# A change to a kernel

A Trainium2 kernel in raw Bass. Each change is traced through the code before it is run; then its result is given, and at the end why.

## The inputs

From the reference program:

~~~python
kernel_name = 'mk_lm_tower_d2_tok_ids256_r4_1a3ced'
~~~

The reference program's inputs, by name, type and shape:

~~~text
x: int32 [8, 512]
L0_tok_emb_byte: float32 [64, 64]
L0_tok_hash_tables: float32 [4, 1024, 64]
L0_tok_Wq: float32 [64, 64]
L0_tok_bq: float32 [64]
L0_tok_conv_w: float32 [64, 1, 4]
L0_tok_conv_b: float32 [64]
L0_tok_Win: float32 [132, 128]
L0_tok_b_in: float32 [128]
L0_tok_Wg: float32 [128, 32]
L0_tok_bg: float32 [32]
L0_tok_Wi: float32 [128, 32]
L0_tok_bi: float32 [32]
L0_tok_Wo: float32 [32, 128]
L0_tok_bo: float32 [128]
L0_tok_ln_g: float32 [128]
L0_tok_ln_b: float32 [128]
L0_tok_mlp_w: float32 [3, 128, 128]
L0_tok_mlp_b: float32 [3, 128]
L0_tok_Wout: float32 [128, 64]
L0_tok_bout: float32 [64]
L0_attn_Wq: float32 [64, 64]
L0_attn_bq: float32 [64]
L0_attn_Wk: float32 [64, 64]
L0_attn_bk: float32 [64]
L0_attn_Wv: float32 [64, 64]
L0_attn_bv: float32 [64]
L0_attn_Wo: float32 [64, 64]
L0_attn_bo: float32 [64]
L0_attn_shift_logits: float32 [4, 4]
L0_attn_alibi_slope: float32 [4]
L0_ffn_W1: float32 [64, 256]
L0_ffn_b1: float32 [256]
L0_ffn_Wg: float32 [256, 8]
L0_ffn_bg: float32 [8]
L0_ffn_Wd: float32 [8, 256, 64]
L0_ffn_bd: float32 [8, 64]
L1_attn_Wqkv: float32 [64, 1536]
L1_attn_bqkv: float32 [1536]
L1_attn_W0: float32 [512, 64]
L1_attn_b0: float32 [64]
L1_ffn_Wq_pk: float32 [64, 512]
L1_ffn_pk_keys: float32 [2, 64, 8, 32]
L1_ffn_Wq: float32 [64, 512]
L1_ffn_keys_table: float32 [32768, 64]
L1_ffn_values_table: float32 [32768, 64]
L1_ffn_Wo: float32 [512, 64]
~~~

## The kernel

This version passes the check below. Parts that the changes do not touch are left out, as marked.

~~~python
from contextlib import ExitStack
import concourse.bass as bass
from concourse import mybir
F32 = mybir.dt.float32
BF16 = mybir.dt.bfloat16
I32 = mybir.dt.int32
U32 = mybir.dt.uint32
ALU = mybir.AluOpType
ACT = mybir.ActivationFunctionType
AX = mybir.AxisListType
P = 128
D = 64
B, T = 8, 512
NTOK = B * T
TT = T // P
EPS = 1e-5
class Steps:
    def __init__(self, eng, sem):
        self.eng, self.sem, self.n = eng, sem, 0
    def did(self, ins):
        ins.then_inc(self.sem, 1)
        self.n += 1
        return self.n
    def wait(self, n=None):
        self.eng.wait_ge(self.sem, self.n if n is None else n)
# ... lines 26 to 29 left out
def held(eng, sem, value, passed):
    eng.wait_ge(sem, value)
    eng.sem_inc(passed, 1)
def bc(ap, axis, n):
    a = ap.unsqueeze(axis)
    shape = list(a.shape)
    shape[axis] = n
    return a.broadcast_to(shape)
# ... lines 38 to 44 left out
def ln_apply(dve, s, xn, x, moments, std):
    s.did(dve.reciprocal(std[:, :], std[:, :]))
    s.wait()
    for t in range(TT):
        ins = dve.tensor_scalar(xn[:, t, :], x[:, t, :], moments[:, t, 0:1], std[:, t:t + 1], ALU.subtract, ALU.mult)
# ... lines 50 to 58 left out
E_TOK, H_TOK, S_TOK, KC, NM, NR = 64, 128, 32, 4, 4, 3
VOCAB, BASE, HASH_MOD = 64, 257, 1024
WINDOWS, MATCH_OFFSETS = (2, 4, 8, 16), (1, 2, 4, 8)
NW, WMAX, CHUNK = len(WINDOWS), 16, 32
# ... lines 63 to 81 left out
def tower_tok(nc, w, x, xpad, h_out):
    with ExitStack() as ctx:
# ... lines 84 to 88 left out
        def sem(name):
            sems.append(ctx.enter_context(nc.semaphore("tok_" + name)))
            return sems[-1]
# ... lines 92 to 116 left out
        ident = sb("ident", [P, P])
# ... lines 118 to 142 left out
        with nc.Block() as block:
# ... lines 144 to 152 left out
            def _(pool):
                pool.iota(vocab_id_i[:, :], [[0, 1]], base=0, channel_multiplier=1).then_inc(gp_made, 1)
                pool.iota(table_base[:, :], [[HASH_MOD, NW]], base=0, channel_multiplier=0).then_inc(gp_made, 1)
                pool.memset(ident[:, :], 0.0).then_inc(gp_made, 1)
# ... lines 157 to 212 left out
        rows = [sb(f"rows{b}", [P, TT, NW, E_TOK]) for b in R]
# ... lines 214 to 242 left out
        chars_in = [sem(f"chars_in{b}") for b in R]
        rows_in = [nc.alloc_semaphore(f"tok_rows_in{b}") for b in R]
        stored = [sem(f"stored{b}") for b in R]
# ... lines 246 to 248 left out
        S = {n: sem(n) for n in names.split()}
        dve_steps, pool_passed, pe_passed = sem("dve_steps"), sem("pool_passed"), sem("pe_passed")
        with nc.Block() as block:
# ... lines 252 to 278 left out
            def _(pool):
                pool.sem_inc(S["rows_used"], 2)
                with pool.Fori(0, B // 2) as i:
                    for b in R:
                        pool.wait_ge(S["rows_used"], 2 * i + b + 1)
# ... lines 284 to 291 left out
            def _(dve):
# ... lines 293 to 301 left out
                with dve.Fori(0, B // 2) as i:
# ... lines 303 to 311 left out
                    for b in R:
                        dve.wait_ge(S["q_ready"], n[b])
# ... lines 314 to 320 left out
                        dve.tensor_tensor(score[b][:, :, :], score[b][:, :, :], bc(smax[b][:, :], 2, NW), ALU.subtract).then_inc(S["scores_centred"], 1)
                    for b in R:
# ... lines 323 to 332 left out
                        dve.sem_inc(S["rows_used"], 1)
                        dve.tensor_reduce(feat[b][:, :, :], prod[b][:, :, :, :].rearrange("p t s e -> p t e s"), AX.X, ALU.add).then_inc(S["feat_ready"], 1)
                    for b in R:
# ... lines 336 to 339 left out
                        for k in range(1, KC):
                            s.wait()
                            ins = dve.scalar_tensor_tensor(conv[b][k % 2][:, :], featT[b][:, k:k + T], conv_w[:, k:k + 1], conv[b][(k + 1) % 2][:, :], ALU.mult, ALU.add)
                            if k < KC - 1:
                                s.did(ins)
                        ins.then_inc(S["conv_ready"], 1)
# ... lines 346 to 369 left out
                    for b in R:
# ... lines 371 to 375 left out
                        dve.tensor_scalar(hid[b][:, :], cen[b][:, :], ln_g[:, 0:1], ln_b[:, 0:1], ALU.mult, ALU.add).then_inc(S["hid_ready"], 1)
                    for l in range(NR):
                        for b in R:
                            dve.wait_ge(S["mlp_act"], 2 * NR * i + 2 * l + b + 1)
                            dve.tensor_tensor(hid[b][:, :], hid[b][:, :], hid_act[b][:, :], ALU.add).then_inc(S["mlp_ready"], 1)
# ... lines 381 to 388 left out
            def _(act):
                with act.Fori(0, B // 2) as i:
                    n = [2 * i + 1, 2 * i + 2]
                    for b in R:
                        act.wait_ge(S["scores_centred"], n[b])
                        act.activation(score_e[b][:, :, :], score[b][:, :, :], ACT.Exp, scale=float(E_TOK) ** -0.5).then_inc(S["exps_ready"], 1)
# ... lines 395 to 416 left out
            def _(pe):
                with pe.Fori(0, B // 2) as i:
                    n = [2 * i + 1, 2 * i + 2]
                    for b in R:
# ... lines 421 to 423 left out
                        mm.then_inc(S["q_ready"], 1)
# ... lines 425 to 468 left out
def shifted_attention(nc, w, h_in, h_out):
    with ExitStack() as ctx:
# ... lines 471 to 475 left out
        def sem(name):
            sems.append(ctx.enter_context(nc.semaphore("at0_" + name)))
            return sems[-1]
# ... lines 479 to 491 left out
        ident = sb("ident", [P, P])
# ... lines 493 to 497 left out
        loaded, gp_made, dve_made, act_made = sem("loaded"), sem("gp_made"), sem("dve_made"), sem("act_made")
# ... lines 499 to 527 left out
        ps_v = ps("ps_v", [P, T])
        x_in, x_used, stored = sem("x_in"), sem("x_used"), sem("stored")
# ... lines 530 to 532 left out
        S = {n: sem(n) for n in names.split()}
        dve_steps, gp_steps = sem("dve_steps"), sem("gp_steps")
        dve_passed, pe_passed, sp_passed = sem("dve_passed"), sem("pe_passed"), sem("sp_passed")
        LOADS = 16 * 10
        with nc.Block() as block:
# ... lines 538 to 546 left out
            def _(pool):
                pool.iota(dist_i[:, :], [[1, FB]], base=P - T, channel_multiplier=-1).then_inc(gp_made, 1)
                pool.memset(ident[:, :], 0.0).then_inc(gp_made, 1)
# ... lines 550 to 572 left out
            def _(dve):
# ... lines 574 to 599 left out
                dve.tensor_tensor(logits[:, :, :], logits[:, :, :], bc(lmax[:, :], 2, NSH), ALU.subtract).then_inc(dve_made, 1)
# ... lines 601 to 605 left out
                dve.tensor_tensor(logits[:, :, :], log_pi[:, :, :], bc(lmax[:, :], 2, NSH), ALU.mult).then_inc(dve_made, 1)
# ... lines 607 to 629 left out
        with nc.Block() as block:
# ... lines 631 to 637 left out
                def body(i, b, more):
                    if more:
                        load(i + 1, 1 - b)
                    held(sp, S["y_ready"], i + 1, sp_passed)
                    held(sp, stored, 16 * i + 32, sp_passed)
                    sp.dma_start(h_out[bass.ds(i * T, T), :].rearrange("(t p) d -> p t d", p=P), y[b][:, :, :]).then_inc(stored, 16)
# ... lines 644 to 646 left out
            def _(dve):
                dve.sem_clear(dve_steps)
# ... lines 649 to 662 left out
                def rests(k, m):
# ... lines 664 to 666 left out
                    dve.scalar_tensor_tensor(rest[m % 2][:, :], high[m % 2][:, :], less_high[m % 2][:, 0:1], ps_T[0:STACK, :],
                                             ALU.mult, ALU.add).then_inc(S["T_used"], 1)
                def stacks(k, b, m):
                    dst = kS[b][m // 2][:, PAD0:] if m % 2 else qS[b][m // 2][:, :]
                    dve.wait_ge(S["middle_ready"], 2 * HEADS0 * k + m + 1)
                    dve.scalar_tensor_tensor(dst, middle[m % 2][:, :], less_middle[m % 2][:, 0:1], rest[m % 2][:, :],
                                             ALU.mult, ALU.add).then_inc(S["parts_ready"], 1)
# ... lines 674 to 682 left out
                def body(i, b, more):
                    def maxima(u):
# ... lines 685 to 688 left out
                        for g in range(2):
                            held(dve, S["scores_ready"], 2 * UNITS * i + 2 * u + g + 1, dve_passed)
                            dve.tensor_tensor_reduce(att[k][:, 2 * g:2 * g + 2, :], ps_att[g][:, :, :], bias[:, h, 2 * g:2 * g + 2, off:off + T], 1.0, -3.0e38,
                                                     ALU.add, ALU.max, rowmax[k][:, g:g + 1]).then_inc(S["scores_used"], 1)
                        dve.wait_ge(S["scores_used"], 2 * UNITS * i + 2 * u + 2)
                        dve.tensor_reduce(negmax[k][:, :], rowmax[k][:, :], AX.X, ALU.max, negate=True).then_inc(S["max_ready"], 1)
# ... lines 695 to 726 left out
                    dve.sem_inc(S["y_ready"], 1)
# ... lines 728 to 730 left out
            def _(act):
# ... lines 732 to 734 left out
                def item(k, b, n):
                    act.wait_ge(S["T_ps"], use(k, n) + 1)
                    if n == TRANSPOSE:
                        act.activation(xnT[0:D, :], ps_T[0:D, :], ACT.Copy).then_inc(S["T_used"], 1)
                    elif n == VALUE:
                        act.activation(vT[:, PAD0:], ps_T[0:D, :], ACT.Copy).then_inc(S["T_used"], 1)
                    elif n < SUM:
                        act.activation(high[n % 2][:, :], ps_T[0:STACK, :], ACT.Copy).then_inc(S["high_ready"], 1)
                    else:
                        act.activation(vsum[b][:, :, :], ps_T[:, 0:TT * D].rearrange("p (t d) -> p t d", d=D), ACT.Copy).then_inc(S["T_used"], 1)
                def middles(k, m):
# ... lines 746 to 748 left out
                    act.activation(middle[m % 2][:, :], rest[m % 2][:, :], ACT.Copy).then_inc(S["middle_ready"], 1)
# ... lines 750 to 760 left out
                def body(i, b, more):
                    def exponentials(u):
                        act.wait_ge(S["max_ready"], UNITS * i + u + 1)
                        if u >= 2:
                            act.wait_ge(S["summed"], UNITS * i + u - 1)
                        act.activation(prob[u % 2][:, :, :], att[u % 2][:, :, :], ACT.Exp, bias=negmax[u % 2][:, 0:1],
                                       accum_out=total[u % 6][:, 0:1]).then_inc(S["probs_ready"], 1)
                    def transposed(u):
                        act.wait_ge(S["pT_ps"], UNITS * i + u + 1)
                        if u >= 2:
                            act.wait_ge(S["ctx_ps"], UNITS * i + u - 1)
                        act.activation(probT[u % 2][:, :, :], ps_pT[:, :].rearrange("p (t q) -> p t q", t=TT), ACT.Copy).then_inc(S["pT_ready"], 1)
                    for step in range(UNITS + 3):
                        if more and step == FIRST - 1:
                            root(i + 1)
                        if more and 0 <= step - FIRST < ITEMS:
                            step_of(i + 1, 1 - b, step - FIRST)
                        if step >= 3:
                            transposed(step - 3)
                        if step < UNITS:
                            exponentials(step)
                sequences(act, prepare, body)
            @block.gpsimd
            def _(pool):
                pool.sem_clear(gp_steps)
                s = Steps(pool, gp_steps)
                def summed_values(k, part):
# ... lines 788 to 792 left out
                    else:
                        s.wait()
                        pool.tensor_tensor(vsumT[0][:, :], vsumT[0][:, :], vsumT[1][:, :], ALU.add).then_inc(S["vsum_made"], 1)
# ... lines 796 to 799 left out
                def body(i, b, more):
                    for u in range(UNITS):
                        pool.wait_ge(S["probs_ready"], UNITS * i + u + 1)
                        if u >= 3:
                            pool.wait_ge(S["pT_ps"], UNITS * i + u - 2)
                        pool.tensor_tensor(psum_p[u % 3][:, :, :], prob[u % 2][:, 0:2, :], prob[u % 2][:, 2:4, :], ALU.add).then_inc(S["summed"], 1)
                        if more and 0 <= u - FIRST - 2 < 3:
                            summed_values(i + 1, u - FIRST - 2)
# ... lines 808 to 886 left out
PAIRS = HEADS1 // 2
ROWS3 = 3 * NTOK
BD_PARTS = 3
def experts_and_projection(nc, w, w1_, h_in, h_out, qkvT):
    with ExitStack() as ctx:
# ... lines 892 to 896 left out
        def sem(name):
            sems.append(ctx.enter_context(nc.semaphore("exp_" + name)))
            return sems[-1]
# ... lines 900 to 912 left out
        ident = sb("ident", [P, P])
# ... lines 914 to 930 left out
        rows = [sb(f"rows{f}", [P, T, 3]) for f in range(PAIRS)]
# ... lines 932 to 935 left out
        loaded, gp_made = sem("loaded"), sem("gp_made")
        stored = [sem(f"stored{f}") for f in range(PAIRS)]
        names = ("x_in x_used moments_ready std_ready xn_ready y_moments_ready y_std_ready yn_ready T_ps T_used hid_ps hid_ready "
                 "gates_exp y_ps y_used y_ready y_stored rows_ps rows_dve rows_act")
        S = {n: sem(n) for n in names.split()}
        dve_steps, dve_passed, pe_passed, sp_passed = sem("dve_steps"), sem("dve_passed"), sem("pe_passed"), sem("sp_passed")
        with nc.Block() as block:
# ... lines 943 to 955 left out
            def _(pool):
                pool.iota(expert_id_i[:, :], [[1, EXPERTS]], base=0, channel_multiplier=0).then_inc(gp_made, 1)
                pool.memset(ident[:, :], 0.0).then_inc(gp_made, 1)
# ... lines 959 to 1000 left out
        with nc.Block() as block:
            @block.sync
            def _(sp):
                for f in range(PAIRS):
                    sp.sem_inc(stored[f], 16)
                sp.sem_inc(S["y_stored"], 32)
                def load(k, b):
                    sp.dma_start(x[b][:, :, :], h_in[bass.ds(k * T, T), :].rearrange("(t p) d -> p t d", p=P)).then_inc(S["x_in"], 16)
                def store_rows(k, f):
                    held(sp, S["rows_act"], 8 * k + 2 * f + 4, sp_passed)
                    held(sp, S["rows_dve"], 4 * k + f + 2, sp_passed)
                    sp.dma_start(qkvT[f, :, bass.ds(k * 3 * T, 3 * T)], rows[f][:, :, :].rearrange("p t c -> p (t c)")).then_inc(stored[f], 16)
                def body(k, b, experts, more, project):
                    if more:
                        if project:
                            held(sp, S["x_used"], k, sp_passed)
                        held(sp, S["x_in"], 16 * k + 16, sp_passed)
                        load(k + 1, 1 - b)
                    if project:
                        store_rows(k - 1, 0)
                        store_rows(k - 1, 1)
                    if experts:
                        held(sp, S["y_ready"], k + 1, sp_passed)
                        held(sp, S["y_stored"], 16 * k + 32, sp_passed)
                        sp.dma_start(h_out[bass.ds(k * T, T), :].rearrange("(t p) d -> p t d", p=P), y[b][:, :, :]).then_inc(S["y_stored"], 16)
                    if project:
                        store_rows(k - 1, 2)
                        store_rows(k - 1, 3)
# ... lines 1029 to 1031 left out
                sp.wait_ge(S["y_stored"], 16 * (B + 2))
            @block.vector
            def _(dve):
# ... lines 1035 to 1045 left out
                def first():
                    dve.sem_clear(dve_steps)
# ... lines 1048 to 1051 left out
                def copy_rows(k, f):
                    dve.wait_ge(stored[f], 16 * k + 16)
                    dve.wait_ge(S["rows_ps"], 12 * k + 3 * f + 1)
                    dve.tensor_copy(rows[f][:, :, 0], ps_r[0][:, :]).then_inc(S["rows_dve"], 1)
                def route(k):
# ... lines 1057 to 1060 left out
                    dve.tensor_tensor(prob[:, :, :], g, bc(pmax[:, :], 2, EXPERTS), ALU.subtract).then_inc(S["T_used"], 1)
# ... lines 1062 to 1080 left out
                def weigh(k, b, t):
                    if t == 0:
                        dve.wait_ge(S["y_stored"], 16 * k + 16)
# ... lines 1084 to 1089 left out
                def body(k, b, experts, more, project):
                    if project:
                        transposed(use_projected(k), ynT)
                        copy_rows(k - 1, 0)
                        copy_rows(k - 1, 1)
                    if more:
                        moment(k + 1, 1 - b)
                        normalised(k + 1, 1 - b)
                    if experts:
                        route(k)
                        for t in range(TT):
                            weigh(k, b, t)
                    if more:
                        transposed(use_next(k), xnT[1 - b])
                    if experts:
                        s.wait()
                        s.did(dve.tensor_tensor(y[b][:, :, :], y[b][:, :, :], x[b][:, :, :], ALU.add))
                        s.wait()
                        dve.sem_inc(S["x_used"], 1)
                        dve.sem_inc(S["y_ready"], 1)
                        ln_moments(dve, s, y[b], stats[1], moments[1])
                        dve.sem_inc(S["y_moments_ready"], 1)
                    if project:
                        copy_rows(k - 1, 2)
                    if experts:
                        dve.wait_ge(S["y_std_ready"], k + 1)
                        ln_apply(dve, s, xn[1], y[b], moments[1], std[1]).then_inc(S["yn_ready"], 1)
                    if project:
                        copy_rows(k - 1, 3)
                    if experts:
                        s.restart()
                pipeline(dve, first, body)
            @block.scalar
            def _(act):
# ... lines 1124 to 1126 left out
                def copy_rows(k, f):
                    act.wait_ge(stored[f], 16 * k + 16)
                    for c in range(1, 3):
                        act.wait_ge(S["rows_ps"], 12 * k + 3 * f + c + 1)
                        act.activation(rows[f][:, :, c], ps_r[c][:, :], ACT.Copy).then_inc(S["rows_act"], 1)
                def body(k, b, experts, more, project):
                    if experts:
                        for c in range(HC0):
                            act.wait_ge(S["hid_ps"], HC0 * k + c + 1)
                            act.activation(hidT[b][:, c, :], ps_hid[c][:, :], ACT.Gelu).then_inc(S["hid_ready"], 1)
                    if project:
                        copy_rows(k - 1, 0)
                        copy_rows(k - 1, 1)
                    if more:
                        root(0, k + 1, S["moments_ready"], S["std_ready"])
                    if experts:
                        act.wait_ge(S["T_used"], use_gates(k) + 2)
                        act.activation(prob[:, :, :], prob[:, :, :], ACT.Exp).then_inc(S["gates_exp"], 1)
                    if project:
                        copy_rows(k - 1, 2)
                    if experts:
                        root(1, k, S["y_moments_ready"], S["y_std_ready"])
                    if project:
                        copy_rows(k - 1, 3)
# ... lines 1151 to 1168 left out
                def body(k, b, experts, more, project):
                    if experts:
                        pe.wait_ge(S["T_used"], 3 * k + 1 if project else 2)
                        for c in range(HC0):
                            pe.wait_ge(S["hid_ready"], HC0 * k + c + 1)
                            pe.matmul(ps_hid[c][:, :], w1[:, c * P:(c + 1) * P], xnT[b][:, :], start=True, stop=True).then_inc(S["hid_ps"], 1)
                    if project:
                        transposes(use_projected(k), S["yn_ready"], k, xn[1])
                        pe.wait_ge(S["T_used"], use_projected(k) + 2)
                        rows_of(k - 1, 0)
                        rows_of(k - 1, 1)
                    if experts:
                        pe.wait_ge(S["hid_ready"], HC0 * k + 2 * HC0)
                        pe.wait_ge(S["T_used"], use_gates(k) + 1)
                        for t in range(TT):
                            gates = ps_T[:, t * EXPERTS:(t + 1) * EXPERTS]
                            for c in range(HC0):
                                pe.matmul(gates, hidT[b][:, c, t * P:(t + 1) * P], wg[:, c, :], start=(c == 0), stop=False)
                            mm = pe.matmul(gates, ones_row[:, :], bg[:, :], start=False, stop=True)
                        mm.then_inc(S["T_ps"], 1)
                        for t in range(TT):
                            pe.wait_ge(S["y_used"], TT * k + t + 1)
                            for c in range(HC0):
                                pe.matmul(ps_y[t % 2][:, :], hidT[b][:, c, t * P:(t + 1) * P], wd[:, c, :], start=(c == 0), stop=False)
                            pe.matmul(ps_y[t % 2][:, :], ones_parts[:, :], bd_part[:, :], start=False, stop=True).then_inc(S["y_ps"], 1)
                    if more:
                        transposes(use_next(k), S["xn_ready"], k + 2, xn[0])
                    if project:
                        rows_of(k - 1, 2)
                        rows_of(k - 1, 3)
                pipeline(pe, lambda: transposes(0, S["xn_ready"], 1, xn[0]), body)
        clear_semaphores(nc, sems)
HEADS2, NKEYS, DKEY, TOPK = 8, 64, 32, 16
NKV = NKEYS * NKEYS
GROUPS = 2 * HEADS2
# ... lines 1204 to 1206 left out
while _a < TOPK:
    _n = TOPK // (_a + 1)
    _e = _a
    while _e < TOPK and TOPK // (_e + 1) == _n:
        _e += 1
    RUNS.append((_a, _e, _n))
    _a = _e
CANDS = sum((e - a) * n for a, e, n in RUNS)
KV = 2 * D
# ... lines 1216 to 1254 stand in the diff
def idx_probs(u):
    return PAIRS + u + max(0, (u - 1) // HEADS2)
def idx_outs(t):
    return PAIRS + min(8 * t + 9, UN) + t
TUSES = PAIRS + UN + TT
OUSES = UN + TT
def idx_values(u):
    return u + u // HEADS2
def sequence_pipeline(nc, w1, w2, qkvT, h_in, h_mid, h_out):
    with ExitStack() as ctx:
# ... lines 1265 to 1269 left out
        def sem(name):
            sems.append(ctx.enter_context(nc.semaphore("sq_" + name)))
            return sems[-1]
        R = range(2)
        SCALE = float(D) ** -0.5
        ident = sb("ident", [P, P])
# ... lines 1276 to 1280 left out
        d_negmax, d_bias, d_diag, d_sums, d_attn = (sb("d_" + n, [P, UN]) for n in ("negmax", "bias", "diag", "sums", "attn"))
# ... lines 1282 to 1307 left out
        best_at = sb("best_at", [P, HEADS2, TOPK], U32)
        best_at_f = sb("best_at_f", [P, HEADS2, TOPK])
        is_cand = [sb(f"is_cand{k}", [P, TOPK, CANDS]) for k in R]
        row_f = sb("row_f", [P, HEADS2, TOPK])
        row = [sb(f"row{b}", [P, HEADS2, TOPK], I32) for b in R]
        weight = [sb(f"weight{b}", [P, HEADS2, TOPK]) for b in R]
        wsum = sb("wsum", [P, HEADS2])
        rows = [sb(f"rows{k}", [P, TOPK, KV]) for k in range(GSLOTS)]
        qT = [sb(f"qT{b}", [P, PAIRS, T]) for b in R]
        kv = [sb(f"kv{b}", [P, TT, 2, HEADS2, D]) for b in R]
# ... lines 1318 to 1321 left out
        c_negmax, c_sums, c_inv = (sb("c_" + n, [P, UN]) for n in ("negmax", "sums", "inv"))
        prob = [sb(f"prob{k}", [P, T]) for k in R]
        probT = [sb(f"probT{k}", [P, T]) for k in R]
        out = [sb(f"out{k}", [P, HEADS2, D]) for k in R]
        outT = sb("outT", [P, PAIRS, P])
        y = sb("y", [P, TT, D])
        ps_d = [ps(f"ps_d{k}") for k in R]
        ps_v = ps("ps_v")
        ps_f = ps("ps_f")
        ps_c = [ps(f"ps_c{k}") for k in R]
        ps_t = ps("ps_t")
        ps_o = ps("ps_o")
# ... lines 1334 to 1343 stand in the diff
            def _(sp):
                for dst, src in ((wpkT, "Wq_pkT"), (keysT, "keysT")):
                    sp.dma_start(dst[:, :, :], w2[src]).then_inc(loaded, 16)
                sp.wait_ge(loaded, 32)
                sp.dma_start(wq[:, :], w2["Wq"]).then_inc(loaded, 16)
                sp.dma_start(wo[:, :, :], w2["Wo"].rearrange("(f p) o -> p f o", p=P)).then_inc(loaded, 16)
# ... lines 1350 to 1356 left out
            def _(pool):
                pool.iota(head_base_i[:, :], [[NKV, HEADS2]], base=0, channel_multiplier=0).then_inc(gp_made, 1)
                pool.iota(cand_id_i[:, :], [[1, CANDS]], base=0, channel_multiplier=0).then_inc(gp_made, 1)
                pool.memset(ident[:, :], 0.0).then_inc(gp_made, 1)
                pool.memset(future[:, :], 0.0).then_inc(gp_made, 1)
                pool.wait_ge(gp_made, 4)
                pool.affine_select(out=ident[:, :], in_=ident[:, :], compare_op=ALU.not_equal, fill=1.0, base=0,
# ... lines 1364 to 1385 left out
        with nc.Block() as block:
            @block.sync
            def _(sp):
# ... lines 1389 to 1392 left out
                sp.sem_inc(S["y_stored"], 16)
                def body(r):
                    if r.dia:
                        sp.wait_ge(S["d_used"], r.at(1, 2))
                        for m, dst in enumerate((d_q, d_k, d_v)):
                            src = qkvT[:, :, bass.ds(r.at(T, T + m * NTOK), T)].rearrange("f p t -> p f t")
                            sp.dma_start(dst[:, :, :], src).then_inc(S["d_in"], 16)
                        sp.dma_start(d_x[:, :, :], h_in[bass.ds(r.at(T, T), T), :].rearrange("(t p) d -> p t d", p=P)).then_inc(S["d_in"], 16)
                    if r.cau:
                        held(sp, S["c_used"], r.at(1, 0), sp_passed)
                        for t in range(TT):
                            sp.wait_ge(mid_stored[t], r.at(16, 16))
                        sp.dma_start(c_x[:, :, :], h_mid[bass.ds(r.at(T, -T), T), :].rearrange("(t p) d -> p t d", p=P)).then_inc(S["c_in"], 16)
                    if r.dia:
                        for t in range(TT):
                            sp.wait_ge(S["mid_ready"], r.at(TT, TT + t + 1))
                            sp.dma_start(h_mid[bass.ds(r.at(T, T + t * P), P), :], mid[:, t, :]).then_inc(mid_stored[t], 16)
                    if r.cau:
                        sp.wait_ge(S["y_ready"], r.at(1, 0))
                        sp.dma_start(h_out[bass.ds(r.at(T, -T), T), :].rearrange("(t p) d -> p t d", p=P), y[:, :, :]).then_inc(S["y_stored"], 16)
                rounds(sp, body)
                for t in range(TT):
                    sp.wait_ge(mid_stored[t], 16 * (B + 1))
# ... lines 1416 to 1428 stand in the diff
                rounds(pool, body)
            @block.tensor
            def _(pe):
                pe.sem_inc(S["d_exp"], 2)
                pe.sem_inc(S["d_vals_used"], 1)
                pe.sem_inc(S["f_used"], 1)
                pe.sem_inc(S["c_scores"], 1)
# ... lines 1436 to 1441 stand in the diff
                    def o_at(n):
                        return r.at(OUSES, n - OUSES)
                    def diagonal_scores(u):
                        t, h = divmod(u, HEADS1)
                        f = slice((h % 2) * D, (h % 2 + 1) * D)
                        pe.wait_ge(S["d_exp"], r.at(UN, UN + u + 1))
                        pe.matmul(ps_d[u % 2][:, :], d_k[f, h // 2, t * P:(t + 1) * P], d_q[f, h // 2, :],
                                  start=True, stop=True).then_inc(S["d_scores"], 1)
                    def causal_scores(u):
                        t, h = divmod(u, HEADS2)
                        f = slice((h % 2) * D, (h % 2 + 1) * D)
                        pe.wait_ge(S["c_probs"], r.at(UN, u + 1 - UN))
                        q = qT[1 - r.par][f, h // 2, t * P:(t + 1) * P]
# ... lines 1455 to 1458 left out
                        pe.matmul(ps_c[u % 2][:, own], ident[:, :], future[:, :], start=False, stop=True).then_inc(S["c_scores"], 1)
                    def causal_transposes(u):
                        pe.wait_ge(S["c_probs"], r.at(UN, u + 3 - UN))
                        pe.wait_ge(S["t_used"], t_at(idx_probs(u) + 1))
                        for k in range(u // HEADS2 + 1):
                            mm = pe.transpose(ps_t[:, k * P:(k + 1) * P], prob[u % 2][:, k * P:(k + 1) * P], ident[:, :])
                        mm.then_inc(S["t_ps"], 1)
                    def causal_values(u):
                        t, h = divmod(u, HEADS2)
                        pe.wait_ge(S["t_used"], t_at(idx_probs(u) + 2))
                        pe.wait_ge(S["o_used"], o_at(idx_values(u) + 1))
                        for k in range(t + 1):
                            mm = pe.matmul(ps_o[:, 0:D], probT[u % 2][:, k * P:(k + 1) * P], kv[1 - r.par][:, k, 1, h, :],
                                           start=(k == 0), stop=(k == t))
                        mm.then_inc(S["o_ps"], 1)
                    def causal_projection(t):
                        pe.wait_ge(S["t_used"], t_at(idx_outs(t) + 1))
                        pe.wait_ge(S["o_used"], o_at(idx_values(8 * t + 7) + 2))
                        for f in range(PAIRS):
                            mm = pe.transpose(ps_t[:, f * P:(f + 1) * P], out[t % 2][:, 2 * f:2 * f + 2, :].rearrange("p h c -> p (h c)"), ident[:, :])
                        mm.then_inc(S["t_ps"], 1)
                        pe.wait_ge(S["t_used"], t_at(idx_outs(t) + 2))
# ... lines 1481 to 1486 stand in the diff
                        for f in range(PAIRS):
                            pe.wait_ge(S["t_used"], t_at(f + 1))
                            for t in range(TT):
                                mm = pe.transpose(ps_t[:, t * P:(t + 1) * P], kv[1 - r.par][:, t, 0, 2 * f:2 * f + 2, :].rearrange("p h c -> p (h c)"), ident[:, :])
                            mm.then_inc(S["t_ps"], 1)
                        pe.wait_ge(S["t_used"], t_at(PAIRS + 1))
                        causal_scores(0)
                    if r.dia:
                        pe.wait_ge(S["d_in"], r.at(64, 128))
                        diagonal_scores(0)
                    for j in range(UN + 2):
                        t, h = divmod(j, 8)
                        if r.dia and j + 1 < UN:
                            diagonal_scores(j + 1)
                        if r.cau:
                            if j + 1 < UN:
                                causal_scores(j + 1)
                            if 1 <= j <= UN:
# ... lines 1505 to 1507 left out
                        if j < UN and 2 <= h <= 4 and r.compared(t):
                            x = xnT[:, (t + 2 + r.early) % TT, :]
                            pe.wait_ge(S["f_used"], r.front_uses(t) + h - 1)
                            if h < 4:
                                mm = pe.matmul(ps_f[:, :], x, wsim[:, (h - 2) * 512:(h - 1) * 512], start=True, stop=True)
                            else:
                                for f in range(PAIRS):
                                    mm = pe.matmul(ps_f[:, f * P:(f + 1) * P], wq[:, f * P:(f + 1) * P], x, start=True, stop=True)
# ... lines 1516 to 1521 stand in the diff
                            pe.wait_ge(S["f_used"], r.front_uses(t) + (3 if r.compared(t) else 0) + 1)
                            held(pe, S["xn_ready"], r.at(TT, TT + t + 1), pe_passed)
# ... lines 1524 to 1529 stand in the diff
                def body(r):
                    def t_at(n):
                        return r.at(TUSES, n - TUSES)
                    if r.cau:
                        for f in range(PAIRS):
                            act.wait_ge(S["t_ps"], t_at(f + 1))
                            act.activation(kT[:, f, :], ps_t[:, :], ACT.Copy).then_inc(S["t_used"], 1)
                    for j in range(UN + 2):
                        t, h = divmod(j, 8)
                        if r.dia and j < UN:
                            act.wait_ge(S["d_bias"], r.at(UN, UN + j + 1))
                            act.wait_ge(S["d_exp"], r.at(UN, UN + j + 1))
                            act.activation(exp_out[j % 2][:, :], ps_d[j % 2][:, :], ACT.Exp, bias=d_bias[:, j:j + 1], scale=SCALE,
                                           accum_out=d_sums[:, j:j + 1]).then_inc(S["d_exp"], 1)
                        if r.cau:
                            if j < UN:
                                w_ = (t + 1) * P
                                act.wait_ge(S["c_max"], r.at(UN, j + 1 - UN))
                                act.activation(prob[j % 2][:, 0:w_], ps_c[j % 2][:, 0:w_], ACT.Exp, bias=c_negmax[:, j:j + 1],
                                               accum_out=c_sums[:, j:j + 1]).then_inc(S["c_probs"], 1)
                            if 1 <= j <= UN:
                                u = j - 1
                                w_ = (u // HEADS2 + 1) * P
                                if u >= 2:
                                    act.wait_ge(S["o_ps"], r.at(OUSES, idx_values(u - 2) + 1 - OUSES))
                                act.wait_ge(S["t_ps"], t_at(idx_probs(u) + 1))
                                act.activation(probT[u % 2][:, 0:w_], ps_t[:, 0:w_], ACT.Copy).then_inc(S["t_used"], 1)
                        if j < UN and 2 <= h <= 4 and r.compared(t):
                            n = (t + 2 + r.early) % TT
                            act.wait_ge(S["f_ps"], r.front_uses(t) + h - 1)
                            if h < 4:
                                if h == 2:
                                    act.wait_ge(S["sim_used"], r.at(TT, t + 3 + r.early))
                                ins = act.activation(sim[n % 2][:, (h - 2) * HEADS2:(h - 1) * HEADS2, :], ps_f[:, :].rearrange("p (g k) -> p g k", k=NKEYS), ACT.Copy)
                                ins.then_inc(S["f_used"], 1)
# ... lines 1565 to 1567 left out
                            else:
                                past(act, S["c_scores"], r.at(UN, (1 - UN) if t < 2 else (8 * (t - 1) + 1 - UN)))
                                half = r.par if t < 2 and not r.early else 1 - r.par
                                act.activation(qT[half][:, :, n * P:(n + 1) * P], ps_f[:, :].rearrange("p (f t) -> p f t", t=P), ACT.Copy,
                                               scale=float(D) ** -0.5).then_inc(S["f_used"], 1)
                                act.wait_ge(S["f_used"], r.front_uses(t) + 4)
                                act.sem_inc(S["q_ready"], 1)
                        if j < UN and h == 5 and r.chosen(t):
                            act.wait_ge(S["best_centred"], r.at(TT, t + 2 + r.early))
                            wt = weight[(t + 1 + r.early) % 2]
                            act.activation(wt[:, :, :], wt[:, :, :], ACT.Exp).then_inc(S["weight_exp"], 1)
                        if j < UN and h == 7 and r.dia:
                            a = d_attn[:, t * HEADS1:(t + 1) * HEADS1]
                            act.wait_ge(S["d_pre"], r.at(TT, TT + t + 1))
                            act.activation(a, a, ACT.Exp).then_inc(S["d_attn"], 1)
                            act.wait_ge(S["moments_ready"], r.at(TT, TT + t + 1))
                            act.activation(std[:, :], moments[:, 1:2], ACT.Sqrt, bias=eps[:, 0:1]).then_inc(S["std_ready"], 1)
                            act.wait_ge(S["f_ps"], r.front_uses(t) + (3 if r.compared(t) else 0) + 1)
                            act.activation(xnT[:, t, :], ps_f[0:D, 0:P], ACT.Copy).then_inc(S["f_used"], 1)
# ... lines 1587 to 1592 stand in the diff
                s = Steps(dve, dve_steps)
                dve.sem_inc(S["sim_used"], 2)
                def diagonal_unit(r, u):
                    t = u // HEADS1
                    dve.wait_ge(S["d_scores"], r.at(UN, UN + u + 1))
                    s.did(dve.tensor_tensor(diag_out[u % 2][:, :], ps_d[u % 2][:, t * P:(t + 1) * P], ident[:, :], ALU.mult))
                    s.did(dve.tensor_reduce(d_negmax[:, u:u + 1], ps_d[u % 2][:, :], AX.X, ALU.max, negate=True))
                    s.wait()
                    s.did(dve.tensor_reduce(d_diag[:, u:u + 1], diag_out[u % 2][:, :], AX.X, ALU.add))
                    dve.tensor_scalar(d_bias[:, u:u + 1], d_negmax[:, u:u + 1], SCALE, None, ALU.mult).then_inc(S["d_bias"], 1)
                    if u % HEADS1 == HEADS1 - 1:
                        units = slice(u + 1 - HEADS1, u + 1)
                        s.wait()
                        dve.wait_ge(S["d_bias"], r.at(UN, UN + u + 1))
                        dve.scalar_tensor_tensor(d_attn[:, units], d_diag[:, units], SCALE, d_bias[:, units], ALU.mult, ALU.add).then_inc(S["d_pre"], 1)
                def diagonal_tile(r, t):
# ... lines 1609 to 1611 left out
                    s.did(dve.tensor_tensor(d_x[:, t, :], d_x[:, t, :], b0[:, :], ALU.add))
# ... lines 1613 to 1616 left out
                    s.did(dve.tensor_tensor(weighted[:, :, :], ps_v[:, :].rearrange("p (h o) -> p h o", o=D), bc(d_attn[:, units], 2, D), ALU.mult))
                    s.wait()
                    dve.sem_inc(S["d_vals_used"], 1)
# ... lines 1620 to 1680 left out
                def choose(r, t, piece):
                    b = (t + 1 + r.early) % 2
                    if piece == 0:
                        held(dve, S["sim_ready"], r.at(TT, t + 2 + r.early), dve_passed)
# ... lines 1685 to 1690 left out
                    elif piece == 3:
                        best8(HEADS2, best, best_at, cand, cand_rest)
                    elif piece == 4:
                        next8(HEADS2, best, best_at, cand_rest)
                        dve.tensor_tensor(weight[b][:, :, :], best[:, :, :], best[:, :, 0:1].broadcast_to([P, HEADS2, TOPK]), ALU.subtract).then_inc(S["best_centred"], 1)
                        s.did(dve.tensor_copy(best_at_f[:, :, :], best_at[:, :, :]))
                        s.wait()
                    elif piece == 5:
                        table_rows(range(HEADS2 // 2))
                    elif piece == 6:
                        table_rows(range(HEADS2 // 2, HEADS2))
                        s.did(dve.tensor_copy(row[b][:, :, :], row_f[:, :, :]))
                        s.wait()
                        dve.sem_inc(S["row_ready"], 1)
                        dve.wait_ge(S["weight_exp"], r.at(TT, t + 2 + r.early))
                        s.did(dve.tensor_reduce(wsum[:, :], weight[b][:, :, :], AX.X, ALU.add))
# ... lines 1707 to 1724 stand in the diff
                    dve.wait_ge(S["c_scores"], r.at(UN, u + 2 - UN))
                    dve.tensor_reduce(c_negmax[:, u:u + 1], ps_c[u % 2][:, 0:w_], AX.X, ALU.max, negate=True).then_inc(S["c_max"], 1)
                def causal_normalise(r, u):
                    t, h = divmod(u, HEADS2)
                    dve.wait_ge(S["o_ps"], r.at(OUSES, idx_values(u) + 1 - OUSES))
                    s.did(dve.reciprocal(c_inv[:, u:u + 1], c_sums[:, u:u + 1]))
                    s.wait()
                    dve.tensor_scalar(out[t % 2][:, h, :], ps_o[:, 0:D], c_inv[:, u:u + 1], None, ALU.mult).then_inc(S["o_used"], 1)
                def causal_tile(r, t):
                    if t == 0:
                        dve.wait_ge(S["c_in"], r.at(16, 0))
                        dve.wait_ge(S["y_stored"], r.at(16, 0))
                    dve.wait_ge(S["o_ps"], r.at(OUSES, idx_values(8 * t + 7) + 2 - OUSES))
                    dve.tensor_tensor(y[:, t, :], ps_o[:, 0:D], c_x[:, t, :], ALU.add).then_inc(S["o_used"], 1)
                    if t == TT - 1:
                        dve.wait_ge(S["o_used"], r.at(OUSES, 1))
                        dve.sem_inc(S["y_ready"], 1)
                        dve.sem_inc(S["c_used"], 1)
                def body(r):
                    if r.dia:
# ... lines 1745 to 1750 stand in the diff
                            choose(r, t, h)
                        if r.cau and j < UN:
# ... lines 1753 to 1760 stand in the diff
                            diagonal_tile(r, t)
                    s.restart()
                rounds(dve, body)
        clear_semaphores(nc, sems)
LAID = (["x"] + ["L0_tok_" + n for n in (
    "emb_byteT hash_rows Wq bq conv_w conv_b Win b_in Wg bg Wi bi WoT bo ln_g ln_b mlp_w mlp_bT Wout bout").split()]
# ... lines 1767 to 1811 left out
~~~

## The check

Each version is built for the chip and then run in the instruction-level simulator with its race detector on. The run must end, and the outputs must be finite and agree with the reference within bounds. A version can fail by a data race, a semaphore race, a deadlock, NaN or inf, wrong values, a read of memory that it has not written, or a refusal by the build. The simulator fills memory that was never written with NaN and refuses most reads of bytes that still belong to an earlier tile.

## Change 1, to the kernel above

~~~diff
--- before.py
+++ after.py
@@ -1216,39 +1216,31 @@
 GSLOTS = 4
 UN = TT * HEADS2
 class Round:
-    def __init__(self, q, c):
-        self.q, self.c = q, c
+    def __init__(self, c):
+        self.c = c
         self.par = c % 2
-        loop = q is not None
-        self.dia = loop or c < B - 1
-        self.mix = loop or 0 <= c < B
-        self.cau = loop or c >= 1
-        self.early = int(not loop and c < 0)
+        self.dia = c < B - 1
+        self.mix = 0 <= c < B
+        self.cau = c >= 1
+        self.early = int(c < 0)
     def at(self, each, offset):
-        if self.q is None:
-            return each * self.c + offset
-        return 2 * each * self.q + (each * self.c + offset)
+        return each * self.c + offset
     def chosen(self, t):
         if self.early:
             return t == 2
-        return self.q is not None or 4 * self.c + t + 1 < B * TT
+        return 4 * self.c + t + 1 < B * TT
     def compared(self, t):
         if self.early:
             return t in (1, 2)
-        return self.q is not None or 4 * self.c + t + 2 < B * TT
+        return 4 * self.c + t + 2 < B * TT
     def front_uses(self, t):
         if self.early:
             return t + 3 * max(0, t - 1)
         each = 3 if not self.dia else 4
         return self.at(16, 10 + each * t)
 def rounds(eng, body):
-    body(Round(None, -1))
-    body(Round(None, 0))
-    with eng.Fori(0, B // 2 - 1) as q:
-        body(Round(q, 1))
-        body(Round(q, 2))
-    body(Round(None, B - 1))
-    body(Round(None, B))
+    for c in range(-1, B + 1):
+        body(Round(c))
 def past(eng, sem, value):
     if not isinstance(value, int) or value > 0:
         eng.wait_ge(sem, value)
@@ -1334,10 +1326,10 @@
         loaded, gp_made, dve_made, pe_made, zeroed = sem("loaded"), sem("gp_made"), sem("dve_made"), sem("pe_made"), sem("zeroed")
         names = ("d_in d_used d_scores d_bias d_exp d_pre d_attn d_vals d_vals_used mid_ready "
                  "moments_ready std_ready xn_ready f_ps f_used sim_ready sim_used best_centred weight_exp row_ready "
-                 "rows_used q_ready kv_ready c_in c_used c_scores c_max c_probs t_ps t_used o_ps o_used y_ready y_stored")
+                 "weight_ready rows_weighted mix_ps mix_used q_ready kv_ready c_in c_used c_scores c_max c_probs t_ps t_used o_ps o_used y_ready y_stored")
         S = {n: sem(n) for n in names.split()}
         mid_stored = [sem(f"mid_stored{t}") for t in range(TT)]
-        dve_steps, sp_passed, dve_passed, pe_passed, pool_passed = (sem(n) for n in ("dve_steps", "sp_passed", "dve_passed", "pe_passed", "pool_passed"))
+        dve_steps, sp_passed, dve_passed, pe_passed, pool_passed, act_passed = (sem(n) for n in ("dve_steps", "sp_passed", "dve_passed", "pe_passed", "pool_passed", "act_passed"))
         gathered = [nc.alloc_semaphore(f"sq_gathered{k}") for k in range(GSLOTS)]
         with nc.Block() as block:
             @block.sync
@@ -1416,13 +1408,12 @@
                 sp.wait_ge(S["y_stored"], 16 * (B + 1))
             @block.gpsimd
             def _(pool):
-                pool.sem_inc(S["rows_used"], GSLOTS)
                 def body(r):
                     for j in range(UN if r.mix else 0):
                         t, h = divmod(j, HEADS2)
                         if h == 0:
                             held(pool, S["row_ready"], r.at(TT, t + 1), pool_passed)
-                        held(pool, S["rows_used"], r.at(UN, j + 1), pool_passed)
+                        held(pool, S["mix_ps"], r.at(UN, j + 1), pool_passed)
                         for k in range(TOPK):
                             pool.indirect_dma_start(rows[j % GSLOTS][:, k, :], None, w2["table"],
                                                     bass.IndirectOffsetOnAxis(row[t % 2][:, h, k:k + 1], 0)).then_inc(gathered[j % GSLOTS], 16)
@@ -1436,6 +1427,8 @@
                 pe.sem_inc(S["c_probs"], 2)
                 pe.sem_inc(S["t_used"], 1)
                 pe.sem_inc(S["o_used"], 1)
+                pe.sem_inc(S["mix_used"], 1)
+                pe.sem_inc(S["mix_ps"], GSLOTS)
                 def body(r):
                     def t_at(n):
                         return r.at(TUSES, n - TUSES)
@@ -1481,6 +1474,15 @@
                         for f in range(PAIRS):
                             mm = pe.matmul(ps_o[:, 0:D], outT[:, f, :], wo[:, f, :], start=(f == 0), stop=(f == PAIRS - 1))
                         mm.then_inc(S["o_ps"], 1)
+                    def mix(u):
+                        held(pe, S["mix_used"], r.at(UN, u + 1), pe_passed)
+                        if r.dia and u % HEADS2 == HEADS2 - 1:
+                            pe.wait_ge(S["d_vals_used"], r.at(TT, TT + u // HEADS2 + 2))
+                        held(pe, S["rows_weighted"], r.at(UN, u + 1), pe_passed)
+                        slot = rows[u % GSLOTS]
+                        for g in range(TOPK // 4):
+                            mm = pe.matmul(ps_v[:, :], ident[:, :], slot[:, 4 * g:4 * g + 4, :].rearrange("p k c -> p (k c)"), start=(g == 0), stop=(g == TOPK // 4 - 1))
+                        mm.then_inc(S["mix_ps"], 1)
                     if r.cau:
                         pe.wait_ge(S["q_ready"], r.at(TT, 0))
                         held(pe, S["kv_ready"], r.at(1, 0), pe_passed)
@@ -1516,6 +1518,8 @@
                             mm.then_inc(S["f_ps"], 1)
                         if j < UN and h == 7 and r.dia:
                             pe.wait_ge(S["d_vals_used"], r.at(TT, TT + t + 1))
+                            if r.mix:
+                                pe.wait_ge(S["mix_used"], r.at(UN, j + 1))
                             for f in range(PAIRS):
                                 mm = pe.matmul(ps_v[:, f * P:(f + 1) * P], d_v[:, f, t * P:(t + 1) * P], w0[:, f, :], start=True, stop=True)
                             mm.then_inc(S["d_vals"], 1)
@@ -1524,6 +1528,8 @@
                             pe.transpose(ps_f[0:D, 0:P], xn[:, :], ident[:, :]).then_inc(S["f_ps"], 1)
                         if r.cau and j >= 9 and h == 1:
                             causal_projection(t - 1)
+                        if r.mix and j < UN:
+                            mix(j)
                 rounds(pe, body)
             @block.scalar
             def _(act):
@@ -1587,6 +1593,14 @@
                         if r.cau and j >= 9 and h == 1:
                             act.wait_ge(S["t_ps"], t_at(idx_outs(t - 1) + 1))
                             act.activation(outT[:, :, :], ps_t[:, :].rearrange("p (f t) -> p f t", t=P), ACT.Copy).then_inc(S["t_used"], 1)
+                        if r.mix and j < UN:
+                            if h == 0:
+                                held(act, S["weight_ready"], r.at(TT, t + 1), act_passed)
+                            act.wait_ge(gathered[j % GSLOTS], r.at(16 * TOPK * UN // GSLOTS, 16 * TOPK * (j // GSLOTS + 1)))
+                            slot = rows[j % GSLOTS]
+                            for k in range(TOPK):
+                                ins = act.activation(slot[:, k, :], slot[:, k, :], ACT.Copy, scale=weight[t % 2][:, h, k:k + 1])
+                            ins.then_inc(S["rows_weighted"], 1)
                 rounds(act, body)
             @block.vector
             def _(dve):
@@ -1707,18 +1721,13 @@
                         s.wait()
                         s.did(dve.reciprocal(wsum[:, :], wsum[:, :]))
                         s.wait()
-                        s.did(dve.tensor_tensor(weight[b][:, :, :], weight[b][:, :, :], bc(wsum[:, :], 2, TOPK), ALU.mult))
-                        s.wait()
+                        dve.tensor_tensor(weight[b][:, :, :], weight[b][:, :, :], bc(wsum[:, :], 2, TOPK), ALU.mult).then_inc(S["weight_ready"], 1)
                 def mix(r, u):
                     t, h = divmod(u, HEADS2)
-                    slot = rows[u % GSLOTS]
-                    dve.wait_ge(gathered[u % GSLOTS], r.at(16 * TOPK * UN // GSLOTS, 16 * TOPK * (u // GSLOTS + 1)))
-                    s.did(dve.tensor_tensor(slot[:, :, :], slot[:, :, :], bc(weight[t % 2][:, h, :], 2, KV), ALU.mult))
-                    s.wait()
-                    s.did(dve.tensor_reduce(kv[r.par][:, t, :, h, :], slot[:, :, :].rearrange("p j (m c) -> p m c j", m=2), AX.X, ALU.add))
-                    s.wait()
-                    dve.sem_inc(S["rows_used"], 1)
+                    dve.wait_ge(S["mix_ps"], r.at(UN, u + 1 + GSLOTS))
+                    dve.tensor_reduce(kv[r.par][:, t, :, h, :], ps_v[:, :].rearrange("p (k m c) -> p m c k", k=4, m=2), AX.X, ALU.add).then_inc(S["mix_used"], 1)
                     if u == UN - 1:
+                        dve.wait_ge(S["mix_used"], r.at(UN, UN + 1))
                         dve.sem_inc(S["kv_ready"], 1)
                 def causal_max(r, u):
                     w_ = (u // HEADS2 + 1) * P
@@ -1745,6 +1754,8 @@
                         held(dve, S["d_in"], r.at(64, 128), dve_passed)
                     for j in range(UN + 2):
                         t, h = divmod(j, 8)
+                        if r.mix and 1 <= j <= UN:
+                            mix(r, j - 1)
                         if r.dia and j < UN:
                             diagonal_unit(r, j)
                         if j < UN and r.chosen(t):
@@ -1753,8 +1764,6 @@
                             causal_max(r, j)
                         if r.cau and j >= 2:
                             causal_normalise(r, j - 2)
-                        if r.mix and j < UN:
-                            mix(r, j)
                         if r.cau and j >= 9 and h == 1:
                             causal_tile(r, t - 1)
                         if r.dia and j < UN and h == 7:
~~~

### Trace

1. The hunks in order.
- `Round` and `rounds`: the loop register `q` goes. Rounds c = -1..8 are unrolled for every engine.
- Semaphores: `rows_used` goes; `weight_ready`, `rows_weighted`, `mix_ps`, `mix_used` and `act_passed` come.
- Pool: the gather gate becomes `mix_ps`.
- PE: initial increments (`mix_used` 1, `mix_ps` 4), a new `mix(u)` into `ps_v`, an added wait before the `d_vals` matmuls, and a call `mix(j)` at the end of each step.
- ACT: 16 in-place scalings of `rows[j % 4]`.
- DVE `choose`: the last multiply increments `weight_ready`, with no `s.did` or `s.wait`.
- DVE `mix`: one reduce of `ps_v` into `kv`, called with j-1 at the start of step j.

2. Are the flags of the unrolled rounds equal to the old ones? The loop covered c = 1..6. `dia` is c < 7, true. `chosen` at c=6, t=3 tests 28 < 32, true. `compared` tests 29 < 32, true. `mix` and `cau` are true. `par` was 1, 0 alternating, and c % 2 is the same. `at` gives each*c+offset, the same number. Rounds -1, 0, 7, 8 already ran with integers, so integer slices and waits up to 14336+2048 were already emitted. Equal.

3. Semaphore budget. The change is net +4. The sequence stage holds 37 named ones plus 19 others, far below 256, the core's count, of which some are reserved. `act_passed` goes through `sem()`, so it joins `sems`.

4. Slot reuse. Pool gather j waits `mix_ps >= 32c+j+1`. With the initial 4, j=0..3 of c=0 pass at once; j=4 needs 5, so mix(0) has ended its read of `rows[0]`. For c=7, j=31 the value is 256, which means 252 mixes, the last being global index 251, and gather 255 reuses its slot. Correct. `gathered[j % 4]` at 2048c+256(j//4+1) is the full count of 16 DMAs of 16 for that use. The next batch for that slot waits for `mix_ps`, so it cannot fill in for missing increments.

5. Rows path. ACT waits for `gathered`, scales k=0..15, and the last activation increments `rows_weighted`. Is k=0 complete when k=15 increments? The Trainium skill's PSUM page says the ScalarE queue is strict FIFO, and its VectorE page warns of stale same-engine reads only for dependent ones; the 16 activations touch disjoint [P,128] pieces. `ln_apply` likewise has only its final instruction increment `yn_ready`, though on DVE. The PE waits `rows_weighted >= 32c+u+1`, exactly the batch of u.

6. Operands. The activation is Copy with `scale=weight[t % 2][:, h, k:k+1]`, a [P,1] fp32 SBUF operand; the Trainium skill's page on ScalarE lists per-partition scale pointers, for SBUF operands and whichever table is read. The matmul has `ident` [128,128] stationary and 4*128 = 512 fp32 moving columns, one bank. Four passes accumulate with start at g=0. Column k*128+c holds the sum over g of row 4g+k. The reduce views `(k m c)` as p m c k with k=4, m=2, c=64, and its output `kv[:, t, :, h, :]` is [P,2,64]. This equals the old sum over 16 rows, differently associated. All 512 columns are written before the read.

7. `ps_v` is now shared. mix(u) waits `mix_used >= 32c+u+1`: initial 1 plus all previous reduces. `d_vals` at j=8t+7 waits `mix_used >= 32c+j+1`, so the reduce of j-1 is over. mix(8t+7) waits `d_vals_used >= 4c+4+t+2`. For c=0, t=0 that is 6: initial 1, four tiles of round -1, one of this round. For c=6, t=3 it is 33, the total 1+32. Other u chain through `mix_used`; round 7 has no diagonal.

8. Open question: mix(0) of round 0 has no wait on `d_vals_used`, while tile 3 of round -1 used `ps_v` last. On the PE, step 31 of round -1 does `held(pe, S["xn_ready"], 4)`, and `xn` of tile 3 is normalised from `mid`, built from `weighted`, which is the read of `ps_v`. The DVE also does `s.wait()` before `dve.sem_inc(S["d_vals_used"], 1)` ahead of the later moments. ACT waits `moments_ready >= 4` as well. Parts of `diagonal_tile` are left out, but that data flow is required for `xn`. Closed by the `xn_ready` hold.

9. Weights. `weight_ready` counts: round -1 gives 1 (t=2), rounds 0..6 give 28, round 7 gives 3, total 32. ACT at h=0 wants 4c+t+1, at most 32. Tile t+1 is finished by the DVE within tile t, so c=0, t=1 finds 2. Overwrite: weight for t+1 goes to the buffer of t-1 at DVE step 8t+4, whose opening wait covered mix(8t+3), hence all ACT scalings of tile t-1. The two DVE writes of one buffer are joined through the same chain, because ACT waited `weight_ready`.

10. `row` reuse. The DVE used to wait `gathered` itself. Now `mix_ps` comes from PE after `rows_weighted`, from ACT after `gathered`. At step 8t+6, before `row[(t+1) % 2]` is rewritten, mixes through 8t+5 are done, so the offsets of tile t-1 have been consumed.

11. `kv`. Round c reads `kv[1-par]` and DVE writes `kv[par]`, last read in round c-1. The DVE's first write waits for mix(0) of round c, behind those reads in PE order, and the skill's TensorE page says matmuls complete in program order. `kv_ready` follows a wait `mix_used >= 32c+33`, that is 1+32(c+1), every reduce. Correct.

12. Lost waits on the DVE. The removed `s.wait()` calls might have covered other read-after-writes. `diagonal_unit` waits itself, `causal_normalise` waits between reciprocal and use, and the shown parts of `choose` wait themselves. Diagonal work in round -1 and causal work in round 8 already ran without mix. Lines 1620 to 1680 and 1685 to 1690 are left out, so the rest of `choose` cannot be tested there.

13. Deadlock walk, middle step j. DVE opens with mix(j-1), which needs PE mix(j-1), the end of PE step j-1. That needs ACT's weighting j-1, which needs ACT step j-1: `d_bias(j-1)`, `c_max(j-1)` and, at h=7, `moments_ready`, all made in DVE step j-1. PE issues `diagonal_scores(j)` before mix(j-1). At j=7: PE `d_vals` needs mix(6) reduced, at the start of DVE step 7; DVE makes `xn`; PE transposes it before mix(7); ACT copies `xnT` before weighting 7. At j=9, PE projection and ACT `outT` both stand before mixing, and of PE and ACT work `causal_tile` only needs them. Last trip: DVE j=32 takes mix(31), and PE round c+1 holds on `kv_ready` after its own mix(31). No edge goes backward. Lines 1505 to 1507 are left out, but DVE normalise(j-2) stands in its step j just as before.

14. Initial increments: `mix_used` is incremented by PE, then by DVE only after `mix_ps >= 5`, which the PE gives later in its stream. `mix_ps` has one incrementing engine. No ambiguous wait.

15. Weighing: no fault was found. The riskiest new access is PE mix(0) of round 0 overwriting `ps_v` after the diagonal read, closed by `held(pe, S["xn_ready"], ...)` at step 31. Residual risk lies in same-engine DVE dependences inside the omitted part of `choose`. The forecast is a pass.

Verdict before the run: it passes the check (chance of passing: 84 in 100).

### Result

The version passed the check. It also gave the right result on a Trainium2 chip.

## Why change 1 passed

A near version deadlocked:

~~~text
DeadlockException: Deadlock detected!
simulate(): machine quiescent with 22 timeline(s) still parked — deadlock:
  core 0 I-14330: parked on SemWait { wait: SyncWait { sync_type: semaphore, id: 232, ant_name: Some("sq_rows_weighted"), wait_mode: sem_ge_imm, wait_value: Some(8), wait_reg: None }, receive_overhead_ns: 12 }
  core 0 I-18603: parked on SemWait { wait: SyncWait { sync_type: semaphore, id: 224, ant_name: Some("sq_f_ps"), wait_mode: sem_ge_imm, wait_value: Some(14), wait_reg: None }, receive_overhead_ns: 8 }
[cut]
~~~

From that version to this one (the hunks that bear on the fault; 2 others are left out):

~~~diff
--- before.py
+++ after.py
@@ -1532,7 +1524,4 @@
                                 mm = pe.matmul(ps_v[:, f * P:(f + 1) * P], d_v[:, f, t * P:(t + 1) * P], w0[:, f, :], start=True, stop=True)
                             mm.then_inc(S["d_vals"], 1)
-                        if r.mix and j < UN:
-                            mix(j)
-                        if j < UN and h == 7 and r.dia:
                             pe.wait_ge(S["f_used"], r.front_uses(t) + (3 if r.compared(t) else 0) + 1)
                             held(pe, S["xn_ready"], r.at(TT, TT + t + 1), pe_passed)
@@ -1540,4 +1529,6 @@
                         if r.cau and j >= 9 and h == 1:
                             causal_projection(t - 1)
+                        if r.mix and j < UN:
+                            mix(j)
                 rounds(pe, body)
             @block.scalar
~~~

The easiest place to break is step 7 of each tile, where PE, ACT and DVE meet twice. On PE, `pe.transpose(ps_f[0:D, 0:P], xn[:, :], ident[:, :])` must precede `mix(j)`. ACT takes them in the same order: it copies `ps_f` into `xnT`, then scales the slot's rows and increments `rows_weighted`. This version calls `mix(j)` last in the PE step, so the orders agree.

The near version called `mix(j)` between the `d_vals` matmuls and that transpose. In round 0, `mix(7)` waits for `rows_weighted` at 0+7+1 = 8, the first parked wait. ACT's eighth weighting stands behind its `f_ps` wait of 10+3+1 = 14, the second parked wait. The increment to 14 comes from the transpose behind `mix(7)`, so the cycle is closed. The message names no engines; the code places the first wait on PE and the second on ACT.

Both waits lie in round 0, which was straight-line code in both versions, so the unrolling does not explain the deadlock. The deciding rule comes from the code: each engine meets its waits in stream order, and an increment placed behind a wait cannot satisfy it. The near version on a chip: not run.

The trace in hindsight. Step 13 decided it: "PE transposes it before mix(7); ACT copies `xnT` before weighting 7". That is exactly the order the near version broke. The recounts hold: 256 and 252 in step 4, 6 and 33 in step 7, 32 weights in step 9, 32c+33 in step 11.

Step 3's "far below 256" counts one stage only. That count did not establish the kernel's headroom; the passing build settles that the allocation fits. Steps 8, 12 and 13 touched left-out lines, and the pass finds no fault there in the simulator. The stated chip result shows right values there too. Step 15 named the `ps_v` reuse as riskiest, though the ordering in step 13 was the narrower margin.

To carry over. When a new wait is put into one engine's stream, check that no increment the awaited engine needs first, here the transpose's `f_ps`, stands behind that wait in the same stream.
